# A change to a kernel

A Trainium2 kernel in raw Bass for eight cores. Each change is traced through the code before it is run; then its result is given, and at the end why.

## The inputs

From the reference program:

~~~python
kernel_name = 'mk_prb_d1_jaxref_1024_2b498a'
def setup_inputs(seed: int = 0):
    np.random.seed(seed)
    _w = jnp.asarray
    def _L0_attn_setup():
        import jax, jax.numpy as jnp
        import numpy as np
        B, S, D_IN, D_OUT = (4, 2048, 1024, 1024)
        key = jax.random.key(seed)
        ks = jax.random.split(key, 7)
        return {'X': jax.random.normal(ks[0], (B, S, D_IN), dtype=jnp.float32), 'Wq': jax.random.normal(ks[1], (D_IN, D_OUT), dtype=jnp.float32) * (1.0 / np.sqrt(D_IN)), 'bq': jax.random.normal(ks[2], (D_OUT,), dtype=jnp.float32) * 0.02, 'Wk': jax.random.normal(ks[3], (D_IN, D_OUT), dtype=jnp.float32) * (1.0 / np.sqrt(D_IN)), 'bk': jax.random.normal(ks[4], (D_OUT,), dtype=jnp.float32) * 0.02, 'Wv': jax.random.normal(ks[5], (D_IN, D_OUT), dtype=jnp.float32) * (1.0 / np.sqrt(D_IN)), 'bv': jax.random.normal(ks[6], (D_OUT,), dtype=jnp.float32) * 0.02}
    _L0_attn_in = _L0_attn_setup()
    def _L0_ffn_setup():
        import jax, jax.numpy as jnp
        import numpy as np
        EMB = 1024
        FF = 4 * EMB
        def _ternary(w):
            scale = jnp.maximum(jnp.mean(jnp.abs(w)), 1e-08)
            w_t = jnp.clip(jnp.round(w / scale), -1.0, 1.0)
            return w + jax.lax.stop_gradient(w_t - w)
        key = jax.random.key(seed)
        kx, k1, k2, kb1, kb2 = jax.random.split(key, 5)
        x = jax.random.normal(kx, (4, 2048, EMB), dtype=jnp.float32)
        lim1 = 1.0 / np.sqrt(EMB)
        lim2 = 1.0 / np.sqrt(FF)
        W1 = jax.random.uniform(k1, (FF, EMB), jnp.float32, -lim1, lim1)
        b1 = jax.random.uniform(kb1, (FF,), jnp.float32, -lim1, lim1)
        W2 = jax.random.uniform(k2, (EMB, FF), jnp.float32, -lim2, lim2)
        b2 = jax.random.uniform(kb2, (EMB,), jnp.float32, -lim2, lim2)
        return {'x': x, 'W1': W1, 'b1': b1, 'W2': W2, 'b2': b2}
    _L0_ffn_in = _L0_ffn_setup()
    _d = {
        "L0_attn_X": _L0_attn_in["X"],
        "L0_attn_Wq": _L0_attn_in["Wq"],
        "L0_attn_bq": _L0_attn_in["bq"],
        "L0_attn_Wk": _L0_attn_in["Wk"],
        "L0_attn_bk": _L0_attn_in["bk"],
        "L0_attn_Wv": _L0_attn_in["Wv"],
        "L0_attn_bv": _L0_attn_in["bv"],
        "L0_ffn_W1": _L0_ffn_in["W1"],
        "L0_ffn_b1": _L0_ffn_in["b1"],
        "L0_ffn_W2": _L0_ffn_in["W2"],
        "L0_ffn_b2": _L0_ffn_in["b2"],
    }
    _x0 = _d["L0_attn_X"]
    _d["L0_attn_X"] = jax.random.normal(jax.random.fold_in(jax.random.key(seed), 1), (16, 4096, 1024), dtype=_x0.dtype)
    del _x0
    return _d
~~~

## The kernel

This version passes the check below. Lines that stand in the diff are not repeated here, as marked.

~~~python
import numpy as np
import ml_dtypes
from contextlib import ExitStack
import concourse.bass as bass
import concourse.mybir as mybir
from concourse.bass_utils import run_bass_kernel_spmd
F32 = mybir.dt.float32
BF16 = mybir.dt.bfloat16
FP8 = mybir.dt.float8e4
AF = mybir.ActivationFunctionType
ALU = mybir.AluOpType
AX = mybir.AxisListType
D = 1024
FF = 4096
NJ = 8
NFT = 32
INV = 1.0 / 32.0
G = 8
NZ = 10
class Steps:
    def __init__(self, eng, sem):
        self.eng = eng
        self.sem = sem
        self.n = 0
    def mark(self, ins):
        ins.then_inc(self.sem, 1)
        self.n += 1
    def settle(self):
        self.eng.wait_ge(self.sem, self.n)
def build_program(nc, B, SEQ):
    NG = B * G
    NT = 4 * NG
    ROWS = B * SEQ
    assert SEQ == G * 512 and B == 2
    x_h = nc.dram_tensor("x", [ROWS, D], F32, kind="ExternalInput")
    wqt_h = nc.dram_tensor("wqt", [D, D], F32, kind="ExternalInput")
    wkt_h = nc.dram_tensor("wkt", [D, D], F32, kind="ExternalInput")
    wv_h = nc.dram_tensor("wv", [D, D], F32, kind="ExternalInput")
    w1t_h = nc.dram_tensor("w1t", [D, FF], F32, kind="ExternalInput")
    w2t_h = nc.dram_tensor("w2t", [FF, D], F32, kind="ExternalInput")
    bq_h = nc.dram_tensor("bq_l", [128, 8], F32, kind="ExternalInput")
    bk_h = nc.dram_tensor("bk_l", [128, 8], F32, kind="ExternalInput")
    b1_h = nc.dram_tensor("b1_l", [128, 32], F32, kind="ExternalInput")
    bv_h = nc.dram_tensor("bv_r", [1, D], F32, kind="ExternalInput")
    b2_h = nc.dram_tensor("b2_r", [1, D], F32, kind="ExternalInput")
    id_h = nc.dram_tensor("ident", [128, 128], BF16, kind="ExternalInput")
    tril_h = nc.dram_tensor("trilw", [128, 512], BF16, kind="ExternalInput")
    nmi_h = nc.dram_tensor("nm_init", [128, 32 * NZ], F32, kind="ExternalInput")
    zi_h = nc.dram_tensor("z_init", [128, 32 * NZ], F32, kind="ExternalInput")
    out_h = nc.dram_tensor("out", [ROWS, D], F32, kind="ExternalOutput")
    xs_h = nc.dram_tensor("xs", [G * 128, 4096], BF16, kind="Internal")
    ctx = ExitStack()
    def sb(name, shape, dt):
        return ctx.enter_context(nc.sbuf_tensor(name, shape, dt))
    def sem(name):
        return ctx.enter_context(nc.semaphore(name))
    xnt = sb("xnt", [128, G * 4096], BF16)
    w1s = sb("w1s", [128, NJ * FF], FP8)
    w2s = sb("w2s", [128, NFT * D], FP8)
    r1 = sb("r1", [128, 16384], BF16)
    r2 = sb("r2", [128, 9216], F32)
    r3 = sb("r3", [128, 2048], F32)
    b1l = sb("b1l", [128, 32], F32)
    bql = sb("bql", [128, 8], F32)
    bkl = sb("bkl", [128, 8], F32)
    bqb = sb("bqb", [128, 8], BF16)
    csb = sb("csb", [128, 8], F32)
    kap = sb("kap", [128, 1], F32)
    ident = sb("ident_sb", [128, 128], BF16)
    bst = sb("bst", [128, 4 * 12], F32)
    mv = sb("mv", [128, 4 * 2], F32)
    vpe = sb("vpe", [128, 4], F32)
    lnv = sb("lnv", [128, 4], F32)
    rstd = sb("rstd", [128, 4], F32)
    dd = sb("dd", [128, NT], F32)
    rr = sb("rr", [128, NT], F32)
    mrow = sb("mrow", [128, 32], F32)
    zrow = sb("zrow", [128, 32], F32)
    rz = sb("rz", [128, 32], F32)
    thr = sb("thr", [128, 4], F32)
    acc = sb("acc", [128, 64], F32)
    csum = sb("csum", [128, 2], F32)
    ones = sb("ones_sb", [128, 128], F32)
# ... lines 84 to 89 stand in the diff
    xld = r2[:, 0:4096]
    xnb = r2[:, 4096:6144].bitcast(BF16)
    stg = r2[:, 6144:9216]
    xo = r2[:, 0:5120]
    wv = r2[:, 5120:9216].bitcast(BF16)
    wbk = r3[:, 0:1024]
    trilw = r3[:, 1024:1280].bitcast(BF16)
    nm = r3[:, 1280:1280 + 32 * NZ]
    zc = r3[:, 1600:1600 + 32 * NZ]
    bvb = r3[:, 0:1024]
    b2b = r3[:, 1024:2048]
    ps = ctx.enter_context(nc.psum_tensor("ps", [128, 8 * 512], F32))
    def bank(b, w=512):
        return ps[:, b * 512:b * 512 + w]
# ... lines 104 to 112 stand in the diff
    d_wv = sem("d_wv")
    d_bb = sem("d_bb")
    d_xr = [sem(f"d_xr{i}") for i in range(8)]
    d_xo = [sem(f"d_xo{i}") for i in range(5)]
    d_out = [sem(f"d_out{i}") for i in range(5)]
    pe_t = sem("pe_t")
    pe_b = sem("pe_b")
    pe_a = sem("pe_a")
    pe_c = sem("pe_c")
    pe_q = sem("pe_q")
    pe_s = sem("pe_s")
    pe_r = sem("pe_r")
    pe_h = sem("pe_h")
# ... lines 126 to 131 stand in the diff
    a_q = sem("a_q")
    a_e = sem("a_e")
    a_abs = sem("a_abs")
    a_f = sem("a_f")
    a_h = sem("a_h")
    v_own = sem("v_own")
    v_bk = sem("v_bk")
    v_var = sem("v_var")
# ... lines 140 to 146 stand in the diff
    v_thr = sem("v_thr")
    v_w = sem("v_w")
    v_m = sem("v_m")
# ... lines 150 to 165 stand in the diff
            return w1t_h.ap()[j * 128:(j + 1) * 128, q * 1024:(q + 1) * 1024]
        return w2t_h.ap()[(k - 32) * 128:(k - 31) * 128, :]
    def w_dst(k):
# ... lines 169 to 200 stand in the diff
            sp.dma_start(xo[:, (k % 5) * 1024:(k % 5 + 1) * 1024], x_rows(q)).then_inc(d_xo[k % 5], 16)
        for k in range(5):
            load_xo(k)
        sp.wait_ge(v_fin, 2)
        sp.dma_start(bvb, bv_h.ap().to_broadcast([128, D])).then_inc(d_bb, 16)
        sp.dma_start(b2b, b2_h.ap().to_broadcast([128, D])).then_inc(d_bb, 16)
        for k in range(NT):
            q = 4 * order[k // 4] + k % 4
            sp.wait_ge(v_o, 2 * k + 2)
            sp.dma_start(out_h.ap()[q * 128:(q + 1) * 128, :], xo[:, (k % 5) * 1024:(k % 5 + 1) * 1024]
                         ).then_inc(d_out[k % 5], 16)
            if k % 4 == 3 and k // 4 < G:
                m = k // 4
                sp.wait_ge(pe_o, 2 * k + 2)
                sp.wait_ge(d_xs, 16 * G)
                sp.dma_start(xnt[:, m * 4096:(m + 1) * 4096], xs_h.ap()[m * 128:(m + 1) * 128, :]).then_inc(d_xr[m], 16)
            if k + 5 < NT:
                sp.wait_ge(d_out[k % 5], 16 * (k // 5 + 1))
                load_xo(k + 5)
# ... lines 220 to 243 stand in the diff
        for k in range(NT):
            gp.wait_ge(d_xo[k % 5], 16 * (k // 5 + 1))
            xt = xo[:, (k % 5) * 1024:(k % 5 + 1) * 1024]
            gp.tensor_tensor(xt, xt, b2b, ALU.add).then_inc(p_add, 1)
    def vector_prog(v):
# ... lines 249 to 258 stand in the diff
            own.settle()
            v.tensor_scalar(vpe[:], mv[:].rearrange("p (i k) -> p i k", k=2)[:, :, 1], 1e-5, None, ALU.add
                            ).then_inc(v_var, 1)
        def norm(n):
            v.wait_ge(a_rs, n + 1)
# ... lines 264 to 284 stand in the diff
                v.wait_ge(pe_t, q + 1)
                v.tensor_copy(slot[:, :, i * 128:(i + 1) * 128],
                              bank16(4 + q % 2).rearrange("p (j c) -> p j c", j=NJ)).then_inc(v_xt, 1)
        def term(n, m):
            b, g = divmod(n, G)
            c, qp = divmod(m - tb(n), 4)
            tile = 4 * g + qp
            w = 512 if c < g else (qp + 1) * 128
            src = bank(m % 4, w)
# ... lines 294 to 333 stand in the diff
            own.settle()
            own.mark(v.tensor_reduce(mrow[:], nm3, axis=AX.X, op=ALU.min))
            own.settle()
            v.tensor_tensor(nm3, nm3, mrow[:].unsqueeze(2).to_broadcast([128, 32, NZ]), ALU.subtract).then_inc(v_m, 1)
            v.wait_ge(a_f, b + 1)
            own.mark(v.tensor_tensor(zc, zc, nm, ALU.mult))
            own.settle()
            own.mark(v.tensor_reduce(zrow[:], zc3, axis=AX.X, op=ALU.add))
            own.settle()
            own.mark(v.reciprocal(rz[:], zrow[:]))
# ... lines 344 to 407 stand in the diff
        def rcol(k):
            c = 4 * order[k // 4] + k % 4
            return rr[:, c:c + 1]
        def xtile(k):
            return xo[:, (k % 5) * 1024:(k % 5 + 1) * 1024]
        def bias(k):
            v.wait_ge(p_add, k + 1)
            own.mark(v.scalar_tensor_tensor(xtile(k), bvb, rcol(k), xtile(k), ALU.mult, ALU.add))
        bias(0)
        for k in range(NT):
            v.wait_ge(pe_v, k + 1)
            own.settle()
            v.scalar_tensor_tensor(xtile(k), ps[:, 6 * 512:8 * 512], rcol(k), xtile(k), ALU.mult, ALU.add
                                   ).then_inc(v_v, 1)
            if k + 1 < NT:
                bias(k + 1)
            v.wait_ge(v_v, k + 1)
            for h in range(2):
                v.wait_ge(pe_o, 2 * k + h + 1)
                xh = xtile(k)[:, h * 512:(h + 1) * 512]
                v.tensor_tensor(xh, bank(2 * (k % 2) + h), xh, ALU.add).then_inc(v_o, 1)
    def scalar_prog(a):
        own = Steps(a, a_own)
        def rstds(n):
            a.wait_ge(v_var, n + 1)
            if n >= 1:
                a.wait_ge(v_xn, 4 * n)
            own.mark(a.activation(lnv[:], vpe[:], AF.Ln))
            own.settle()
            a.activation(rstd[:], lnv[:], AF.Exp, scale=-0.5).then_inc(a_rs, 1)
        def term(n, m):
            b, g = divmod(n, G)
            c, qp = divmod(m - tb(n), 4)
            w = 512 if c < g else (qp + 1) * 128
            col = (4 * g + qp) * NZ + (c if c < g else G)
            a.wait_ge(v_mx, m + 1)
# ... lines 444 to 495 stand in the diff
                a.wait_ge(pe_h, m + 1)
                a.activation(ht[:, f * 512:(f + 1) * 512], bank(4 + f % 2), AF.Gelu, bias=b1l[:, f:f + 1]).then_inc(a_h, 1)
    def tensor_prog(t):
        def transposes(n):
            for i in range(4):
                q = 4 * n + i
                t.wait_ge(v_xn, q + 1)
                if q >= 2:
                    t.wait_ge(v_xt, q - 1)
                for j in range(NJ):
                    k = t.transpose(bank16(4 + q % 2)[:, j * 128:(j + 1) * 128],
                                    xnb[:, i * 1024 + j * 128:i * 1024 + (j + 1) * 128], ident[:])
                k.then_inc(pe_t, 1)
        def queries(n):
            slot = (n % G) * 4096
# ... lines 511 to 516 stand in the diff
                    k = t.matmul(bank(6 + m % 2), aw[:, j * 1024 + e * 128:j * 1024 + (e + 1) * 128],
                                 xnt[:, slot + j * 512:slot + (j + 1) * 512], start=j == 0, stop=j == NJ - 1)
                k.then_inc(pe_q, 1)
        def scores(n, c):
            g = n % G
            for qp in range(4):
                m = tb(n) + 4 * c + qp
                w = 512 if c < g else (qp + 1) * 128
                if m >= 4:
                    t.wait_ge(a_e, m - 3)
                for j in range(NJ):
                    o = (n % 2) * 4096 + j * 512 + qp * 128
# ... lines 529 to 600 stand in the diff
            n = order[i]
            slot = (n % G) * 4096
            if n < G:
                t.wait_ge(d_xr[n], 16)
            for f in range(NFT):
                m = i * NFT + f
                if m >= 2:
                    t.wait_ge(a_h, m - 1)
                for j in range(NJ):
                    k = t.matmul(bank(4 + f % 2), w1s[:, j * FF + f * 128:j * FF + (f + 1) * 128],
                                 xnt[:, slot + j * 512:slot + (j + 1) * 512], start=j == 0, stop=j == NJ - 1)
                k.then_inc(pe_h, 1)
            for r in range(4):
                q = 4 * i + r
                if q == 0:
                    t.wait_ge(d_wv, 16)
                    t.wait_ge(a_e, tb(NG - 1) + 4 * G)
                else:
                    t.wait_ge(v_v, q)
                for h in range(2):
                    for j in range(NJ):
                        k = t.matmul(bank(6 + h), xnt[:, slot + j * 512 + r * 128:slot + j * 512 + (r + 1) * 128],
                                     wv[:, j * 1024 + h * 512:j * 1024 + (h + 1) * 512], start=j == 0, stop=j == NJ - 1)
                k.then_inc(pe_v, 1)
                if r == 0:
                    t.wait_ge(a_h, (i + 1) * NFT)
                for h in range(2):
                    if q >= 2:
                        t.wait_ge(v_o, 2 * (q - 2) + h + 1)
                    for f in range(NFT):
                        k = t.matmul(bank(2 * (q % 2) + h), ht[:, f * 512 + r * 128:f * 512 + (r + 1) * 128],
                                     w2s[:, f * 1024 + h * 512:f * 1024 + (h + 1) * 512], start=f == 0, stop=f == NFT - 1)
                    k.then_inc(pe_o, 1)
    blk = ctx.enter_context(nc.Block())
    blk.sync(sync_prog)
    blk.gpsimd(pool_prog)
    blk.vector(vector_prog)
    blk.scalar(scalar_prog)
    blk.tensor(tensor_prog)
    ctx.close()
    return nc
def _host_inputs(L0_attn_Wq, L0_attn_bq, L0_attn_Wk, L0_attn_bk, L0_attn_Wv, L0_attn_bv,
                 L0_ffn_W1, L0_ffn_b1, L0_ffn_W2, L0_ffn_b2):
    f32 = lambda a: np.ascontiguousarray(np.asarray(a, dtype=np.float32))
    trilw = np.ones((128, 512), dtype=ml_dtypes.bfloat16)
    trilw[:, 384:] = np.tril(np.ones((128, 128), dtype=ml_dtypes.bfloat16))
    nm_init = np.full((128, 32, NZ), 1e30, dtype=np.float32)
    z_init = np.zeros((128, 32, NZ), dtype=np.float32)
    for t in range(31):
        nm_init[:, t, NZ - 1] = 0.0
        z_init[:, t, NZ - 1] = 4096 - 128 * (t + 1)
    common = {
        "wqt": f32(np.asarray(L0_attn_Wq).T), "wkt": f32(np.asarray(L0_attn_Wk).T), "wv": f32(L0_attn_Wv),
        "w1t": f32(np.asarray(L0_ffn_W1).T), "w2t": f32(np.asarray(L0_ffn_W2).T),
        "bq_l": f32(np.asarray(L0_attn_bq).reshape(8, 128).T),
        "bk_l": f32(np.asarray(L0_attn_bk).reshape(8, 128).T),
        "b1_l": f32(np.asarray(L0_ffn_b1).reshape(32, 128).T),
        "bv_r": f32(np.asarray(L0_attn_bv).reshape(1, D)),
        "b2_r": f32(np.asarray(L0_ffn_b2).reshape(1, D)),
        "ident": np.eye(128, dtype=ml_dtypes.bfloat16),
        "trilw": trilw,
        "nm_init": nm_init.reshape(128, 32 * NZ),
        "z_init": z_init.reshape(128, 32 * NZ),
    }
    return common
def kernel(L0_attn_X, L0_attn_Wq, L0_attn_bq, L0_attn_Wk, L0_attn_bk,
           L0_attn_Wv, L0_attn_bv, L0_ffn_W1, L0_ffn_b1, L0_ffn_W2, L0_ffn_b2):
    NB, SEQ, _ = L0_attn_X.shape
    ncores = 8
    bpc = NB // ncores
    X = np.ascontiguousarray(np.asarray(L0_attn_X, dtype=np.float32)).reshape(NB * SEQ, D)
    common = _host_inputs(L0_attn_Wq, L0_attn_bq, L0_attn_Wk, L0_attn_bk, L0_attn_Wv,
                          L0_attn_bv, L0_ffn_W1, L0_ffn_b1, L0_ffn_W2, L0_ffn_b2)
    nc = bass.Bass("TRN2", target_bir_lowering=False)
    build_program(nc, bpc, SEQ)
    in_maps = []
    for c in range(ncores):
        m = dict(common)
        m["x"] = np.ascontiguousarray(X[c * bpc * SEQ:(c + 1) * bpc * SEQ, :])
        in_maps.append(m)
    res = run_bass_kernel_spmd(nc, in_maps, core_ids=list(range(ncores)))
    out = np.concatenate([np.asarray(r["out"]) for r in res.results], axis=0)
    return out.reshape(NB, SEQ, D)
~~~

## The check

Each version is built for the chip and then run in the instruction-level simulator with its race detector on. The run must end, and the outputs must be finite and agree with the reference within bounds. A version can fail by a data race, a semaphore race, a deadlock, NaN or inf, wrong values, a read of memory that it has not written, or a refusal by the build. The simulator fills memory that was never written with NaN and refuses most reads of bytes that still belong to an earlier tile.

## Change 1, to the kernel above

~~~diff
--- before.py
+++ after.py
@@ -84,6 +84,9 @@
     wq = w1s[:, 0:16384].bitcast(BF16)
     wk = w1s[:, 16384:32768].bitcast(BF16)
     bkb = w2s[:, 0:2048].bitcast(BF16)
+    wqf = xnt[:, 16384:32768].bitcast(F32)
+    wkf = [xnt[:, 8192:16384].bitcast(F32), w2s[:, 16384:32768].bitcast(F32)]
+    absb = w2s[:].bitcast(F32)
     aw = r1[:, 0:8192]
     qt = r1[:, 8192:16384]
     ht = r1
@@ -104,9 +107,11 @@
     def bank16(b):
         return ps[:, b * 512:(b + 1) * 512].bitcast(BF16)
     d_c = sem("d_c")
-    d_wq = [sem(f"d_wq{i}") for i in range(2)]
-    d_wk = [sem(f"d_wk{i}") for i in range(4)]
-    d_x = [sem(f"d_x{i}") for i in range(4)]
+    d_b = sem("d_b")
+    d_wq = [sem(f"d_wq{i}") for i in range(8)]
+    d_wk = [sem(f"d_wk{i}") for i in range(16)]
+    d_x = [sem(f"d_x{i}") for i in range(7)]
+    d_abs = [sem(f"d_abs{i}") for i in range(8)]
     d_stg = [sem(f"d_stg{i}") for i in range(3)]
     d_xs = sem("d_xs")
     d_ini = [sem("d_ini0"), sem("d_ini1")]
@@ -126,6 +131,8 @@
     pe_v = sem("pe_v")
     pe_o = sem("pe_o")
     a_own = sem("a_own")
+    a_wq = sem("a_wq")
+    a_dot = sem("a_dot")
     a_rs = sem("a_rs")
     a_a = sem("a_a")
     a_c = sem("a_c")
@@ -140,7 +147,8 @@
     v_xn = sem("v_xn")
     v_xt = sem("v_xt")
     v_wbk = sem("v_wbk")
-    v_dot = sem("v_dot")
+    v_wk = sem("v_wk")
+    v_kap = sem("v_kap")
     v_a = sem("v_a")
     v_mx = sem("v_mx")
     v_cs = sem("v_cs")
@@ -150,16 +158,20 @@
     v_fin = sem("v_fin")
     v_v = sem("v_v")
     v_o = sem("v_o")
+    p_wk = sem("p_wk")
+    p_dot = sem("p_dot")
     p_add = sem("p_add")
     def tb(n):
         b, g = divmod(n, G)
         return b * 4 * 36 + 2 * g * (g + 1)
-    def abs_tiles(m):
-        lo, hi = tb(1), tb(7)
-        return [k for k in range(64) if lo + k * (hi - 4 - lo) // 64 == m]
-    def tern_tiles(m):
-        lo, hi = tb(7) + 4, tb(15) + 24
-        return [k for k in range(64) if lo + k * (hi - lo) // 64 == m]
+    abs_terms = {}
+    for k in range(32):
+        abs_terms.setdefault(k * (tb(5) - 4) // 32, []).append(k)
+        abs_terms.setdefault(tb(5) + k * (tb(8) - tb(5) - 6) // 32, []).append(32 + k)
+    tern_terms = {}
+    tern_span = list(range(tb(5) + 1, tb(8) - 2)) + list(range(tb(11), tb(16) - 6))
+    for k in range(64):
+        tern_terms.setdefault(tern_span[k * len(tern_span) // 64], []).append(k)
     def w_src(k):
         if k < 32:
             j, q = divmod(k, 4)
@@ -169,32 +181,67 @@
         return w1s[:, k * 1024:(k + 1) * 1024] if k < 32 else w2s[:, (k - 32) * 1024:(k - 31) * 1024]
     def x_rows(q):
         return x_h.ap()[q * 128:(q + 1) * 128, :]
+    def x_slot(q):
+        return q % 7 if q < 28 else (q - 28) % 4
+    def x_use(q):
+        return q // 7 + 1 if q < 28 else 4 + (q - 28) // 4 + 1
+    def x_tile(q):
+        o = x_slot(q) * 1024 if x_slot(q) < 4 else 6144 + (x_slot(q) - 4) * 1024
+        return r2[:, o:o + 1024]
+    def ln_of(n):
+        g = n % G
+        if n + 3 < NG and n not in (G - 2, G - 1):
+            return [(n + 3, min(4, 4 * g + 4), min(8, 4 * g + 4))]
+        if n == G - 2:
+            return [(G + 1, 12, None)]
+        if n == G - 1:
+            return [(G + 1, None, 6), (G + 2, 20, 24)]
+        return []
+    def dots_in(n):
+        at = []
+        for m, _, kn in ln_of(n):
+            if kn is not None:
+                for i in range(4):
+                    k = kn + 4 + 2 * i
+                    if k < 4 * (n % G) + 4 and not (n == G - 1 and m == G + 2):
+                        at.append((4 * m + i, k))
+        return at
+    def dots_late(n):
+        early = [q for q, _ in dots_in(n)]
+        return [4 * m + i for m, _, kn in ln_of(n) if kn is not None for i in range(4) if 4 * m + i not in early]
+    A_REST = [(6, 0, 6), (7, 0, 7), (0, 1, 0), (1, 1, 1), (2, 1, 2), (3, 1, 3), (4, 1, 6), (5, 1, 7), (6, 1, 0), (7, 1, 1)]
     order = list(range(G, NG)) + list(range(G))
     def sync_prog(sp):
         def load_x(n):
-            for i in range(4):
-                q = 4 * n + i
-                if q >= 4:
-                    sp.wait_ge(v_dot, q - 3)
-                sp.dma_start(xld[:, i * 1024:(i + 1) * 1024], x_rows(q)).then_inc(d_x[i], 16)
-        load_x(0)
-        for dst, src in ((ident[:], id_h.ap()), (bql[:], bq_h.ap()), (bkl[:], bk_h.ap()), (b1l[:], b1_h.ap()),
-                         (trilw, tril_h.ap())):
-            sp.dma_start(dst, src).then_inc(d_c, 16)
+            for q in range(4 * n, 4 * n + 4):
+                if q >= 7:
+                    sp.wait_ge(a_dot, q - 7 + 1 if q < 32 else q - 4 + 1)
+                sp.dma_start(x_tile(q), x_rows(q)).then_inc(d_x[x_slot(q)], 16)
+        def keep(n):
+            sp.wait_ge(v_xt, 4 * n + 4)
+            sp.dma_start(xs_h.ap()[n * 128:(n + 1) * 128, :], xnt[:, n * 4096:(n + 1) * 4096]).then_inc(d_xs, 16)
+        for o in range(8):
+            sp.dma_start(wqf[:, o * 1024:(o + 1) * 1024], wqt_h.ap()[o * 128:(o + 1) * 128, :]).then_inc(d_wq[o], 16)
+        for o in range(8):
+            sp.dma_start(wkf[o // 4][:, (o % 4) * 1024 + 512:(o % 4) * 1024 + 1024],
+                         wkt_h.ap()[o * 128:(o + 1) * 128, 512:1024]).then_inc(d_wk[8 + o], 16)
         sp.dma_start(nm, nmi_h.ap()).then_inc(d_ini[0], 16)
         sp.dma_start(zc, zi_h.ap()).then_inc(d_ini[1], 16)
         load_x(1)
+        load_x(2)
+        keep(0)
+        keep(1)
+        load_x(3)
         for n in range(NG):
-            if n < G:
-                sp.wait_ge(v_xt, 4 * n + 4)
-                sp.dma_start(xs_h.ap()[n * 128:(n + 1) * 128, :], xnt[:, n * 4096:(n + 1) * 4096]).then_inc(d_xs, 16)
-            if n + 2 < NG:
-                load_x(n + 2)
+            if n + 2 < G:
+                keep(n + 2)
             if n == G - 1:
                 sp.wait_ge(v_fin, 1)
                 sp.dma_start(nm, nmi_h.ap()).then_inc(d_ini[0], 16)
                 sp.dma_start(zc, zi_h.ap()).then_inc(d_ini[1], 16)
-        sp.wait_ge(v_dot, NT)
+            if n + 4 < NG:
+                load_x(n + 4)
+        sp.wait_ge(a_dot, NT)
         sp.wait_ge(pe_t, NT)
         def load_xo(k):
             q = 4 * order[k // 4] + k % 4
@@ -220,24 +267,59 @@
         for s in range(5):
             sp.wait_ge(d_out[s], 16 * ((NT - 1 - s) // 5 + 1))
     def pool_prog(gp):
-        for i in range(2):
-            gp.dma_start(wq[:, i * 4096:(i + 1) * 4096].rearrange("p (o c) -> p o c", o=4),
-                         wqt_h.ap()[i * 512:(i + 1) * 512, :].rearrange("(o p) c -> p o c", p=128)).then_inc(d_wq[i], 16)
-        for i in range(4):
-            gp.dma_start(wk[:, i * 2048:(i + 1) * 2048].rearrange("p (o c) -> p o c", o=2),
-                         wkt_h.ap()[i * 256:(i + 1) * 256, :].rearrange("(o p) c -> p o c", p=128)).then_inc(d_wk[i], 16)
-        for k in range(128):
+        def products(n):
+            for i in range(4):
+                q = 4 * n + i
+                gp.wait_ge(v_xn, q + 1)
+                gp.tensor_tensor(x_tile(q), xnb[:, i * 1024:(i + 1) * 1024], wbk, ALU.mult).then_inc(p_dot, 1)
+        def load_abs(k):
+            if k >= 8:
+                gp.wait_ge(a_abs, k - 7)
+            s = (k + 1) % 8
+            gp.dma_start(absb[:, s * 1024:(s + 1) * 1024], w_src(k)).then_inc(d_abs[k % 8], 16)
+        def load_tern(k):
             if k >= 3:
-                if k - 3 < 64:
-                    gp.wait_ge(a_abs, k - 2)
-                else:
-                    gp.wait_ge(v_w, k - 3 - 63)
-            else:
-                gp.wait_ge(d_wk[3], 16)
-            gp.dma_start(stg[:, (k % 3) * 1024:(k % 3 + 1) * 1024], w_src(k % 64)).then_inc(d_stg[k % 3], 16)
+                gp.wait_ge(v_w, k - 2)
+            gp.dma_start(stg[:, (k % 3) * 1024:(k % 3 + 1) * 1024], w_src(k)).then_inc(d_stg[k % 3], 16)
+        for dst, src in ((bql[:], bq_h.ap()), (bkl[:], bk_h.ap())):
+            gp.dma_start(dst, src).then_inc(d_b, 16)
+        for q in range(4):
+            gp.dma_start(x_tile(q), x_rows(q)).then_inc(d_x[q], 16)
+        for dst, src in ((ident[:], id_h.ap()), (b1l[:], b1_h.ap()), (trilw, tril_h.ap())):
+            gp.dma_start(dst, src).then_inc(d_c, 16)
+        for o in range(8):
+            gp.wait_ge(d_wk[8 + o], 16)
+            gp.tensor_copy(wk[:, o * 1024 + 512:(o + 1) * 1024],
+                           wkf[o // 4][:, (o % 4) * 1024 + 512:(o % 4) * 1024 + 1024]).then_inc(p_wk, 1)
+        gp.wait_ge(p_wk, 8)
+        gp.wait_ge(v_wk, 8)
+        for k in range(7):
+            load_abs(k)
+        gp.wait_ge(v_wbk, 2)
+        products(0)
+        gp.wait_ge(pe_c, 2)
+        load_abs(7)
+        products(1)
+        products(2)
+        for n in range(NG):
+            if n == 5:
+                gp.wait_ge(a_dot, 28)
+                for k in range(3):
+                    load_tern(k)
+            for k in range(4 * (n % G) + 5):
+                for m, _, kn in ln_of(n):
+                    if k == kn:
+                        products(m)
+                if k < 4 * (n % G) + 4:
+                    for i in abs_terms.get(tb(n) + k, []):
+                        if i + 8 < 64:
+                            load_abs(i + 8)
+                    for i in tern_terms.get(tb(n) + k, []):
+                        if i + 3 < 64:
+                            load_tern(i + 3)
         gp.wait_ge(v_w, 64)
         gp.wait_ge(pe_t, NT)
-        gp.wait_ge(v_dot, NT)
+        gp.wait_ge(a_dot, NT)
         gp.dma_start(wv.rearrange("p (j c) -> p j c", j=NJ),
                      wv_h.ap().rearrange("(j p) c -> p j c", p=128)).then_inc(d_wv, 16)
         gp.wait_ge(d_bb, 32)
@@ -249,10 +331,10 @@
         own = Steps(v, v_own)
         def stats(n):
             for i in range(4):
-                v.wait_ge(d_x[i], 16 * (n + 1))
+                q = 4 * n + i
+                v.wait_ge(d_x[x_slot(q)], 16 * x_use(q))
                 for h in range(2):
-                    own.mark(v.bn_stats(bst[:, i * 12 + h * 6:i * 12 + h * 6 + 6],
-                                        xld[:, i * 1024 + h * 512:i * 1024 + (h + 1) * 512]))
+                    own.mark(v.bn_stats(bst[:, i * 12 + h * 6:i * 12 + h * 6 + 6], x_tile(q)[:, h * 512:(h + 1) * 512]))
             own.settle()
             for i in range(4):
                 own.mark(v.bn_aggr(mv[:, 2 * i:2 * i + 2], bst[:, i * 12:(i + 1) * 12]))
@@ -264,21 +346,16 @@
             for i in range(4):
                 if n >= 1:
                     v.wait_ge(pe_t, 4 * (n - 1) + i + 1)
-                    v.wait_ge(v_dot, 4 * (n - 1) + i + 1)
-                v.tensor_scalar(xnb[:, i * 1024:(i + 1) * 1024], xld[:, i * 1024:(i + 1) * 1024], mv[:, 2 * i:2 * i + 1],
+                    v.wait_ge(p_dot, 4 * (n - 1) + i + 1)
+                v.tensor_scalar(xnb[:, i * 1024:(i + 1) * 1024], x_tile(4 * n + i), mv[:, 2 * i:2 * i + 1],
                                 rstd[:, i:i + 1], ALU.subtract, ALU.mult).then_inc(v_xn, 1)
-        def dots(n):
-            for i in range(4):
-                q = 4 * n + i
-                v.wait_ge(v_xn, q + 1)
-                v.scalar_tensor_tensor(xld[:, i * 1024:(i + 1) * 1024], xnb[:, i * 1024:(i + 1) * 1024], 1.0, wbk,
-                                       ALU.bypass, ALU.mult, accum_out=dd[:, q:q + 1]).then_inc(v_dot, 1)
-            v.wait_ge(v_dot, 4 * n + 4)
-            own.mark(v.tensor_scalar(dd[:, 4 * n:4 * n + 4], dd[:, 4 * n:4 * n + 4], kap[:, 0:1], None, ALU.add))
         def evac_t(n):
             g = n % G
             if n >= G:
                 v.wait_ge(d_xs, 16 * (g + 1))
+            elif n >= 2:
+                v.wait_ge(a_wq, 8)
+                v.wait_ge(p_wk, 8)
             slot = xnt[:, g * 4096:(g + 1) * 4096].rearrange("p (j c) -> p j c", j=NJ)
             for i in range(4):
                 q = 4 * n + i
@@ -294,40 +371,37 @@
             v.wait_ge(pe_s, m + 1)
             col = tile * NZ + (c if c < g else G)
             if c == g:
+                v.wait_ge(a_dot, 4 * n + qp + 1)
                 own.mark(v.scalar_tensor_tensor(src, src, dd[:, 4 * n + qp:4 * n + qp + 1], trilw[:, 512 - w:512],
                                                 ALU.add, ALU.mult))
                 own.settle()
             v.reduce_max(nm[:, col:col + 1], src, axis=AX.X, negate=True).then_inc(v_mx, 1)
         def ternary(k):
-            n = 64 + k
-            src = stg[:, (n % 3) * 1024:(n % 3 + 1) * 1024]
+            src = stg[:, (k % 3) * 1024:(k % 3 + 1) * 1024]
             w = k // 32
-            v.wait_ge(d_stg[n % 3], 16 * (n // 3 + 1))
+            v.wait_ge(d_stg[k % 3], 16 * (k // 3 + 1))
             own.mark(v.tensor_scalar(w_dst(k), src, thr[:, 2 * w + 1:2 * w + 2], None, ALU.is_lt,
                                  saturate=False))
             own.settle()
             v.scalar_tensor_tensor(w_dst(k), src, thr[:, 2 * w:2 * w + 1], w_dst(k), ALU.is_gt, ALU.subtract,
                                    saturate=False
                                    ).then_inc(v_w, 1)
-        def thresholds():
-            v.wait_ge(a_abs, 64)
-            for w in range(2):
-                v.reduce_sum(csum[:, w:w + 1], acc[:, 32 * w:32 * w + 32], axis=AX.X).then_inc(v_cs, 1)
-            v.wait_ge(pe_r, 1)
+        def thresholds(w):
+            v.wait_ge(a_abs, 32 * w + 32)
+            v.reduce_sum(csum[:, w:w + 1], acc[:, 32 * w:32 * w + 32], axis=AX.X).then_inc(v_cs, 1)
+            v.wait_ge(pe_r, w + 1)
             nw = float(FF * D)
-            for w in range(2):
-                own.mark(v.tensor_scalar(thr[:, 2 * w:2 * w + 1], bank(4)[:, w:w + 1], 0.5 / nw, 0.5e-8, ALU.mult, ALU.max))
-            own.settle()
-            for w in range(2):
-                v.tensor_scalar(thr[:, 2 * w + 1:2 * w + 2], thr[:, 2 * w:2 * w + 1], -1.0, None, ALU.mult
-                                ).then_inc(v_thr, 1)
-            v.wait_ge(v_thr, 2)
+            own.mark(v.tensor_scalar(thr[:, 2 * w:2 * w + 1], bank(4, 1), 0.5 / nw, 0.5e-8, ALU.mult, ALU.max))
+            own.settle()
+            v.tensor_scalar(thr[:, 2 * w + 1:2 * w + 2], thr[:, 2 * w:2 * w + 1], -1.0, None, ALU.mult).then_inc(v_thr, 1)
+            v.wait_ge(v_thr, w + 1)
         def final(b):
             nm3 = nm.rearrange("p (t k) -> p t k", k=NZ)
             zc3 = zc.rearrange("p (t k) -> p t k", k=NZ)
             last = tb(b * G + G - 1) + 4 * G
             v.wait_ge(v_mx, last)
             v.wait_ge(a_e, last)
+            v.wait_ge(a_dot, (b + 1) * 32)
             own.settle()
             own.mark(v.tensor_tensor(nm3[:, :, 0:G], nm3[:, :, 0:G],
                                      dd[:, b * 32:b * 32 + 32].unsqueeze(2).to_broadcast([128, 32, G]), ALU.subtract))
@@ -344,64 +418,57 @@
             own.settle()
             v.tensor_tensor(rr[:, b * 32:b * 32 + 32], zrow[:], rz[:], ALU.mult).then_inc(v_fin, 1)
         own.mark(v.memset(ones[:], 1.0))
-        stats(0)
-        v.wait_ge(d_c, 16 * 5)
+        v.wait_ge(d_b, 32)
         own.mark(v.tensor_copy(bqb[:], bql[:]))
         v.tensor_copy(bkb.rearrange("p (o m) -> p o m", o=NJ), bkl[:].unsqueeze(2).to_broadcast([128, NJ, 128])
                       ).then_inc(v_bk, 1)
+        for o in range(8):
+            v.wait_ge(d_wk[o], 16)
+            v.tensor_copy(wk[:, o * 1024:o * 1024 + 512], wkf[o // 4][:, (o % 4) * 1024:(o % 4) * 1024 + 512]
+                          ).then_inc(v_wk, 1)
+        stats(0)
+        v.wait_ge(pe_b, 2)
+        for h in range(2):
+            v.tensor_scalar(wbk[:, h * 512:(h + 1) * 512], bank(6 + h), INV, None, ALU.mult).then_inc(v_wbk, 1)
+        v.wait_ge(pe_a, 6)
+        v.tensor_scalar(aw[:, 5 * 1024:5 * 1024 + 512], bank(5), INV, None, ALU.mult).then_inc(v_a, 1)
         norm(0)
         evac_t(0)
-        v.wait_ge(pe_b, 2)
-        for h in range(2):
-            own.mark(v.tensor_scalar(wbk[:, h * 512:(h + 1) * 512], bank(6 + h), INV, None, ALU.mult))
-        own.mark(v.tensor_scalar(kap[:], bank(5, 1), INV, None, ALU.mult))
-        own.settle()
-        v.tensor_copy(mrow[:, 0:1], kap[:]).then_inc(v_wbk, 1)
-        dots(0)
         stats(1)
+        v.wait_ge(pe_c, 2)
+        v.tensor_scalar(kap[:], bank(3, 1), INV / D, None, ALU.mult).then_inc(v_kap, 1)
         norm(1)
-        for h in range(2):
-            for dt in range(1, 8, 2):
-                v.wait_ge(pe_a, 8 * h + dt + 1)
-                v.tensor_scalar(aw[:, dt * 1024 + h * 512:dt * 1024 + (h + 1) * 512], bank(dt), INV, None, ALU.mult
-                                ).then_inc(v_a, 1)
         evac_t(1)
-        dots(1)
+        stats(2)
+        norm(2)
+        v.wait_ge(d_c, 16 * 3)
         v.wait_ge(d_ini[0], 16)
         for n in range(NG):
             g = n % G
-            off = 4 * g
             if n == G:
                 v.wait_ge(d_ini[0], 32)
-            for k in range(off + 5):
-                if n != G - 1 and n + 2 < NG:
-                    if k == min(2, off):
-                        stats(n + 2)
-                    if k == min(4, off):
-                        norm(n + 2)
-                    if k == off and n != G - 2:
-                        evac_t(n + 2)
-                if n == G - 1:
-                    if k == 8:
-                        evac_t(G)
-                        dots(G)
-                        stats(G + 1)
-                    if k == 10:
-                        norm(G + 1)
-                    if k == 20:
-                        evac_t(G + 1)
-                if k == off + 4:
+            for k in range(4 * g + 5):
+                if k == 0 and n + 2 < NG and n not in (G - 2, G - 1):
+                    evac_t(n + 2)
+                if n == G - 1 and k == 4:
+                    evac_t(G)
+                if n == G - 1 and k == 16:
+                    evac_t(G + 1)
+                for m, ks, kn in ln_of(n):
+                    if k == ks:
+                        stats(m)
+                    if k == kn:
+                        norm(m)
+                if k == 4 * g + 4:
                     break
                 term(n, tb(n) + k)
-                for t in tern_tiles(tb(n) + k):
-                    ternary(t)
-            if n == G - 2:
-                thresholds()
-            elif n == G - 1:
-                dots(G + 1)
+                for i in tern_terms.get(tb(n) + k, []):
+                    ternary(i)
+            if n == 4:
+                thresholds(0)
+            if n == G - 1:
                 final(0)
-            elif n + 2 < NG:
-                dots(n + 2)
+                thresholds(1)
         final(1)
         v.wait_ge(d_bb, 32)
         v.wait_ge(v_fin, 2)
@@ -444,52 +511,70 @@
             a.activation(bank(m % 4, w), bank(m % 4, w), AF.Exp, bias=nm[:, col:col + 1], accum_out=zc[:, col:col + 1]
                          ).then_inc(a_e, 1)
         def absolute(k):
-            src = stg[:, (k % 3) * 1024:(k % 3 + 1) * 1024]
-            a.wait_ge(d_stg[k % 3], 16 * (k // 3 + 1))
+            s = (k + 1) % 8
+            src = absb[:, s * 1024:(s + 1) * 1024]
+            a.wait_ge(d_abs[k % 8], 16 * (k // 8 + 1))
             a.activation(src, src, AF.Abs, accum_out=acc[:, k:k + 1]).then_inc(a_abs, 1)
-        def queries(n):
+        def dot(q):
+            a.wait_ge(p_dot, q + 1)
+            a.activation(x_tile(q), x_tile(q), AF.Identity, bias=kap[:, 0:1], accum_out=dd[:, q:q + 1]).then_inc(a_dot, 1)
+        def queries(n, late):
             for e in range(8):
                 m = 8 * n + e
                 a.wait_ge(pe_q, m + 1)
                 a.activation(qt[:, (n % 2) * 4096 + e * 512:(n % 2) * 4096 + (e + 1) * 512], bank(6 + m % 2), AF.Identity,
                              bias=csb[:, e:e + 1]).then_inc(a_q, 1)
+                if e % 2 == 1 and e // 2 < len(late):
+                    dot(late[e // 2])
+        for o in range(8):
+            a.dma_start(wkf[o // 4][:, (o % 4) * 1024:(o % 4) * 1024 + 512], wkt_h.ap()[o * 128:(o + 1) * 128, 0:512]
+                        ).then_inc(d_wk[o], 16)
+        for o in range(8):
+            a.wait_ge(d_wq[o], 16)
+            a.activation(wq[:, o * 1024:(o + 1) * 1024], wqf[:, o * 1024:(o + 1) * 1024], AF.Copy).then_inc(a_wq, 1)
         rstds(0)
+        for i in range(5):
+            a.wait_ge(pe_a, i + 1)
+            a.activation(aw[:, i * 1024:i * 1024 + 512], bank(i), AF.Copy, scale=INV).then_inc(a_a, 1)
+        for i in range(10):
+            dt, h, b = A_REST[i]
+            a.wait_ge(pe_a, 6 + i + 1)
+            a.activation(aw[:, dt * 1024 + h * 512:dt * 1024 + (h + 1) * 512], bank(b), AF.Copy, scale=INV
+                         ).then_inc(a_a, 1)
+        a.wait_ge(pe_c, 1)
+        a.activation(csb[:], bank(2, 8), AF.Copy, scale=INV).then_inc(a_c, 1)
         rstds(1)
-        for h in range(2):
-            for dt in range(0, 8, 2):
-                a.wait_ge(pe_a, 8 * h + dt + 1)
-                a.activation(aw[:, dt * 1024 + h * 512:dt * 1024 + (h + 1) * 512], bank(dt), AF.Copy, scale=INV
-                             ).then_inc(a_a, 1)
-        a.wait_ge(pe_c, 1)
-        a.activation(csb[:], bank(0, 8), AF.Copy, scale=INV).then_inc(a_c, 1)
         a.wait_ge(a_c, 1)
-        queries(0)
-        queries(1)
+        a.wait_ge(v_kap, 1)
+        queries(0, [0, 1, 2, 3])
+        rstds(2)
+        queries(1, [4, 5, 6, 7])
         a.wait_ge(d_ini[1], 16)
         for n in range(NG):
             g = n % G
-            off = 4 * g
             if n == G:
                 a.wait_ge(d_ini[1], 32)
-            for k in range(off + 5):
-                if n != G - 1 and n + 2 < NG and k == min(2, off):
-                    rstds(n + 2)
-                if n == G - 1 and k == 8:
-                    rstds(G + 1)
-                if k == off + 4:
+            for k in range(4 * g + 5):
+                for m, ks, _ in ln_of(n):
+                    if k == ks:
+                        rstds(m)
+                if k == 4 * g + 4:
                     break
                 term(n, tb(n) + k)
-                for t in abs_tiles(tb(n) + k):
-                    absolute(t)
-            if n == G - 1:
-                queries(G)
-                queries(G + 1)
-            elif n != G - 2 and n + 2 < NG:
-                queries(n + 2)
+                for i in abs_terms.get(tb(n) + k, []):
+                    absolute(i)
+                for q, kd in dots_in(n):
+                    if kd == k:
+                        dot(q)
             if g == G - 1:
                 b = n // G
                 a.wait_ge(v_m, b + 1)
                 a.activation(nm, nm, AF.Exp, scale=-1.0).then_inc(a_f, 1)
+            if n == G - 1:
+                queries(G, dots_late(n))
+                queries(G + 1, [])
+            elif n != G - 2 and n + 2 < NG:
+                queries(n + 2, ([8, 9, 10, 11] if n == 0 else []) + dots_late(n))
         for i in range(NG):
             for f in range(NFT):
                 m = i * NFT + f
@@ -511,6 +596,12 @@
             t.wait_ge(v_xt, 4 * n + 4)
             for e in range(8):
                 m = 8 * n + e
+                if e == 4 and n == 0:
+                    transposes(1)
+                if e == 4 and n in (6, G):
+                    w = 0 if n == 6 else 1
+                    t.wait_ge(v_cs, w + 1)
+                    t.matmul(bank(4, 1), ones[:], csum[:, w:w + 1], start=True, stop=True).then_inc(pe_r, 1)
                 if m >= 2:
                     t.wait_ge(a_q, m - 1)
                 for j in range(NJ):
@@ -529,72 +620,71 @@
                     k = t.matmul(bank(m % 4, w), qt[:, o:o + 128], xnt[:, c * 4096 + j * 512:c * 4096 + j * 512 + w],
                                  start=j == 0, stop=j == NJ - 1)
                 k.then_inc(pe_s, 1)
-        t.wait_ge(d_c, 16 * 5)
-        transposes(0)
         t.wait_ge(v_bk, 1)
-        t.wait_ge(v_xt, 4)
-        for i in range(2):
-            t.wait_ge(d_wq[i], 16)
-        for h in range(2):
-            for o in range(NJ):
+        for o in range(NJ):
+            t.wait_ge(a_wq, o + 1)
+            t.wait_ge(v_wk, o + 1)
+            for h in range(2):
                 k = t.matmul(bank(6 + h), bkb[:, o * 128:(o + 1) * 128], wq[:, o * 1024 + h * 512:o * 1024 + (h + 1) * 512],
                              start=o == 0, stop=o == NJ - 1)
-        k.then_inc(pe_b, 1)
-        for o in range(NJ):
-            k = t.matmul(bank(5, 1), bkb[:, o * 128:(o + 1) * 128], bqb[:, o:o + 1], start=o == 0, stop=o == NJ - 1)
-        k.then_inc(pe_b, 1)
-        for o in range(NJ):
-            if o % 2 == 0:
-                t.wait_ge(d_wk[o // 2], 16)
-            for dt in range(8):
-                if o == 0 and dt == 5:
-                    t.wait_ge(v_wbk, 1)
+                if o == NJ - 1:
+                    k.then_inc(pe_b, 1)
+            for dt in range(6):
                 k = t.matmul(bank(dt), wq[:, o * 1024 + dt * 128:o * 1024 + (dt + 1) * 128], wk[:, o * 1024:o * 1024 + 512],
                              start=o == 0, stop=o == NJ - 1)
                 if o == NJ - 1:
                     k.then_inc(pe_a, 1)
-        for dt in range(8):
-            if dt % 2 == 0:
-                t.wait_ge(a_a, dt // 2 + 1)
+        t.wait_ge(p_wk, 8)
+        for i in range(10):
+            dt, h, b = A_REST[i]
+            if i < 2:
+                t.wait_ge(v_wbk, i + 1)
+            elif i < 6:
+                t.wait_ge(a_a, i - 1)
             else:
-                t.wait_ge(v_a, dt // 2 + 1)
+                t.wait_ge(a_a, 5 + i - 6 + 1)
             for o in range(NJ):
-                k = t.matmul(bank(dt), wq[:, o * 1024 + dt * 128:o * 1024 + (dt + 1) * 128],
-                             wk[:, o * 1024 + 512:o * 1024 + 1024], start=o == 0, stop=o == NJ - 1)
+                k = t.matmul(bank(b), wq[:, o * 1024 + dt * 128:o * 1024 + (dt + 1) * 128],
+                             wk[:, o * 1024 + h * 512:o * 1024 + (h + 1) * 512], start=o == 0, stop=o == NJ - 1)
             k.then_inc(pe_a, 1)
-        t.wait_ge(a_a, 5)
+            if i == 7:
+                t.wait_ge(d_c, 16 * 3)
+                t.wait_ge(v_a, 1)
+                t.wait_ge(a_a, 5)
+                transposes(0)
+        t.wait_ge(a_a, 5 + 5 + 1)
         for e in range(8):
             for o in range(NJ):
-                k = t.matmul(bank(0)[:, e:e + 1], wk[:, o * 1024 + e * 128:o * 1024 + (e + 1) * 128], bqb[:, o:o + 1],
+                k = t.matmul(bank(2)[:, e:e + 1], wk[:, o * 1024 + e * 128:o * 1024 + (e + 1) * 128], bqb[:, o:o + 1],
                              start=o == 0, stop=o == NJ - 1)
         k.then_inc(pe_c, 1)
-        t.wait_ge(a_a, 8)
-        t.wait_ge(v_a, 8)
-        transposes(1)
+        for o in range(NJ):
+            k = t.matmul(bank(3, 1), bkb[:, o * 128:(o + 1) * 128], bqb[:, o:o + 1], start=o == 0, stop=o == NJ - 1)
+        k.then_inc(pe_c, 1)
+        t.wait_ge(a_a, 15)
         queries(0)
         queries(1)
         t.wait_ge(a_c, 1)
+        t.wait_ge(v_kap, 1)
         for n in range(NG):
             g = n % G
-            t.wait_ge(a_q, 8 * n + 8)
             for c in range(g + 1):
+                if c == 0 and n + 2 < NG and n not in (G - 2, G - 1):
+                    if n + 2 >= 7:
+                        t.wait_ge(v_thr, 1 if n < G else 2)
+                    transposes(n + 2)
                 if n == G - 1:
-                    if c == 2:
+                    if c == 1:
                         transposes(G)
-                    if c == 5:
+                    if c == 4:
                         transposes(G + 1)
-                elif n != G - 2 and n + 2 < NG and c == g:
-                    transposes(n + 2)
+                if c == 0:
+                    t.wait_ge(a_q, 8 * n + 8)
                 scores(n, c)
-            if n == G - 2:
-                t.wait_ge(v_cs, 2)
-                t.wait_ge(v_xt, 4 * G)
-                t.matmul(bank(4)[:, 0:2], ones[:], csum[:, 0:2], start=True, stop=True).then_inc(pe_r, 1)
-                t.wait_ge(v_thr, 2)
-            elif n == G - 1:
+            if n == G - 1:
                 queries(G)
                 queries(G + 1)
-            elif n + 2 < NG:
+            elif n != G - 2 and n + 2 < NG:
                 queries(n + 2)
         t.wait_ge(v_w, 64)
         for i in range(NG):
~~~

### Trace

1. Hunks in order.
- Aliases: `wqf` is xnt groups 4 to 7 as fp32. `wkf` is xnt groups 2 and 3 plus the upper half of w2s. `absb` is all of w2s.
- Semaphores: `d_b`, 8 `d_wq`, 16 `d_wk`, 7 `d_x`, 8 `d_abs`, `a_wq`, `a_dot`, `v_wk`, `v_kap`, `p_wk`, `p_dot`. `v_dot` goes.
- Helpers: `abs_terms`, `tern_terms`, `x_slot`, `x_use`, `x_tile` (seven x tiles, four from q=28), `ln_of`, `dots_in`, `dots_late`, `A_REST`.
- Sync: fp32 weight loads, `load_x` gated by `a_dot`, `keep`.
- Pool: small loads, casts of half of wk, `products`, weight streams.
- Vector: stats and norm on `x_tile`, dots removed, thresholds split per weight, new prologue.
- Scalar: wk loads, wq casts, `dot`, new prologue, queries with `late`.
- Tensor: new order in banks 0 to 7, and `pe_r` split in two.

2. Aliases, before first use. `bkb` covers bytes 0 to 2047 of w2s and `wkf[1]` bytes 16384 to 32767, so they are disjoint. `load_abs(k)` for k=0..6 fills slots 1 to 7 after `gp.wait_ge(p_wk, 8)` and `gp.wait_ge(v_wk, 8)`, so both casts have read `wkf[1]`. Slot 0, over `bkb`, is filled by k=7 after `gp.wait_ge(pe_c, 2)`, behind the last matmul that reads `bkb`. xnt groups 2 and up are written by `evac_t(n)` only after `a_wq` 8 and `p_wk` 8. The vector engine's own casts precede that and are known complete through its wait for `pe_b` 2, since tensor waits `v_wk` 8 before the matmuls that raise `pe_b`; the Pool's wait on them does not matter there. The aliases hold.

3. First matmuls. The tensor queue waits `v_bk` 1, then `a_wq` o+1 and `v_wk` o+1. At o=7, `pe_b` reaches 2 and `pe_a` reaches 6. Eight banks each hold one open group, so no `start` clears another group's bits; the Trainium skill's PSUM page limits that clear to one bank. `bqb` is written before the `v_bk` increment on the same queue. It is marked on `v_own`, while tensor waits only for the later instruction. bqb is first read for `pe_c`, after vector's two settles in `stats(0)`, whose results reach tensor through `v_wbk`. That orders it.

4. A remainder. i=0 and i=1 wait `v_wbk` 1 and 2 for banks 6 and 7. i=2..5 wait `a_a` 1..4 for banks 0..3. i=6 waits `a_a` 6 and reuses bank 6 after its copy. i=7 waits 7, i=8 waits 8 for bank 0, and i=9 waits 9 for bank 1. After i=7, `transposes(0)` uses banks 4 and 5 once `a_a` 5 and `v_a` 1 have freed them. It needs `v_xn` 1..4 from `norm(0)`, which needs only `a_rs` 1. Scalar issues `rstds(0)` before its A copies, and that waits `v_var` 1 from `stats(0)`. `stats(0)` reads tiles 0..3, which the Pool queue loads without any wait. This part advances. c in bank 2 waits `a_a` 11, and 5+6 copies include the (2,1) copy's bank 2 read, which is copy 5+5=10. kappa in bank 3 reads after copy 11, which is (3,1). Both banks are free.

5. Question: can `load_x(1)` complete before anything that depends on it? Its lines are `for q in range(4 * n, 4 * n + 4):` and `if q >= 7: sp.wait_ge(a_dot, q - 7 + 1 ...)`. With n=1, q=4, 5, 6 go to slots 4, 5, 6 at once. q=7 goes to slot 0, still held by tile 0, and waits `a_dot` 1.
The only increment of `a_dot` is in `dot(q)` on scalar, and the first call is `queries(0, [0, 1, 2, 3])` at e=1.

6. What stands before that call on scalar: `rstds(0)`, five copies, ten copies, the `csb` copy, then `rstds(1)`, then waits on `a_c` and `v_kap`, then `queries(0, ...)`. `rstds(1)` begins with `a.wait_ge(v_var, n + 1)`, that is `v_var` 2.
`v_var` 2 comes from `stats(1)` on vector. That loops over q=4..7 and for q=7 executes `v.wait_ge(d_x[0], 16 * 2)`, since `x_slot(7)` is 0 and `x_use(7)` is 2. `d_x[0]` reaches 16 from the Pool's tile 0. The second 16 is the load of q=7, which sync has not issued.

7. The cycle is therefore: sync at q=7 waits `a_dot` 1; scalar must pass `rstds(1)` before `dot(0)`; `rstds(1)` waits `v_var` 2; vector in `stats(1)` waits for tile 7; tile 7 waits for sync. Could another path raise `d_x[0]`? The Pool loads only q=0..3, one per semaphore, so no. Could `dot(0)` run earlier? Scalar's waits hold its stream in program order, and no other `dot` call precedes. Besides, `dot(0)` also needs `kap`, written on vector after `stats(1)`: `v.tensor_scalar(kap[:], bank(3, 1), ...)` follows that call, so `v_kap` closes the same circle a second time. No schedule breaks it.

8. A second place, `late` in `queries`: `if e % 2 == 1 and e // 2 < len(late)` reaches indices 0..3 only. At n=0 the list is `[8, 9, 10, 11] + dots_late(0)`. `dots_in(0)` is empty because kn=4 gives k=8, not below 4, so `dots_late(0)` is 12..15 and the list has eight entries. Dots 12..15 are never issued. Then q=19 would wait `a_dot` 13, whose thirteenth increment would be `dot(16)`, which needs group 4 normalised and hence tile 19. This is a second deadlock, later than the first.

9. Ternary and abs. The span has 81+114=195 entries, so k=0..26 falls in the first part and all k≥32 after `thresholds(1)`. `thresholds(1)` waits `a_abs` 64, so `absb` is dead before w2s is overwritten. Those bytes are safe, though never reached.

10. Weighing: steps 5 to 7 give a certain circular wait in the prologue between sync, scalar and vector, on every schedule. Step 8 gives another later. Nothing before the prologue stop shows an unordered access or an illegal operand among the printed lines. The forecast is that the run stops with sync waiting for `a_dot` 1, scalar for `v_var` 2 and vector for `d_x[0]` 32.

Verdict before the run: it deadlocks (chance of passing: 3 in 100).

### Result

The version deadlocked.

~~~text
DeadlockException: Deadlock detected!
simulate(): machine quiescent with 5 timeline(s) still parked — deadlock:
  Core 0: DVE waits for SP, SP waits for ACT, ACT waits for DVE.
  Core 0: DVE is stuck at I-1091 (EventSemaphore, just before kernel.py:337): d_x0 (Sem126) is 16 and must be >= 32. SP I-68 (DMACopy, kernel.py:219) would add 16, but comes 1 instruction after I-67, where SP is stuck; 11 more instructions would add to it.
  Core 0: SP is stuck at I-67 (EventSemaphore, just before kernel.py:219): a_dot (Sem179) is 0 and must be >= 1. ACT I-3495 (Activation, kernel.py:520) would add 1, but comes 12 instructions after I-3483, where ACT is stuck; 59 more instructions would add to it.
  Core 0: ACT is stuck at I-3483 (EventSemaphore, just before kernel.py:502): v_var (Sem190) is 1 and must be >= 2. DVE I-1100 (TensorScalarPtr, kernel.py:342) would add 1, but comes 9 instructions after I-1091, where DVE is stuck; 14 more instructions would add to it.
  Core 0: PL is stuck at I-532 (EventSemaphore, just before kernel.py:274): v_xn (Sem191) is 4 and must be >= 5. DVE I-1106 (TensorScalarPtr, kernel.py:350) would add 1, but comes 15 instructions after I-1091, where DVE is stuck; 59 more instructions would add to it.
  Core 0: PE is stuck at I-5976 (EventSemaphore, just before kernel.py:608): a_q (Sem183) is 0 and must be >= 1. ACT I-3491 (Activation, kernel.py:525) would add 1, but comes 8 instructions after I-3483, where ACT is stuck; 127 more instructions would add to it.
~~~

## Trying a fix

Steps 5 to 7 found it: `d_x0` 16 of 32, `a_dot` 0 of 1 and `v_var` 1 of 2 are its three arms. The slip recurs: tile 11 needs `dot(4)` before `rstds(2)`, tile 15 needs `dot(8)` before `rstds(3)`. Step 8's dropped dots are mended too.

~~~diff
--- before.py
+++ after.py
@@ -435,7 +435,7 @@
         norm(0)
         evac_t(0)
-        stats(1)
         v.wait_ge(pe_c, 2)
         v.tensor_scalar(kap[:], bank(3, 1), INV / D, None, ALU.mult).then_inc(v_kap, 1)
+        stats(1)
         norm(1)
         evac_t(1)
@@ -544,10 +544,13 @@
         a.wait_ge(pe_c, 1)
         a.activation(csb[:], bank(2, 8), AF.Copy, scale=INV).then_inc(a_c, 1)
-        rstds(1)
         a.wait_ge(a_c, 1)
         a.wait_ge(v_kap, 1)
-        queries(0, [0, 1, 2, 3])
+        dot(0)
+        rstds(1)
+        queries(0, [1, 2, 3])
+        queries(1, [4, 5, 6, 7])
         rstds(2)
-        queries(1, [4, 5, 6, 7])
+        for q in range(8, 12):
+            dot(q)
         a.wait_ge(d_ini[1], 16)
         for n in range(NG):
@@ -575,5 +578,5 @@
                 queries(G + 1, [])
             elif n != G - 2 and n + 2 < NG:
-                queries(n + 2, ([8, 9, 10, 11] if n == 0 else []) + dots_late(n))
+                queries(n + 2, dots_late(n))
         for i in range(NG):
             for f in range(NFT):
~~~

`kap` needs only `pe_c` 2, so `dot(0)` frees tile 7's slot before `rstds(1)`. Dots 0 to 7 precede `rstds(2)`, dots 8 to 11 precede `rstds(3)`, and every late list now holds at most four. Dot order stays 0 to 63. From group 3 on, each needed dot precedes its `rstds`. The remaining risk is a race or a wrong value in the change that the deadlock hid; the recount finds none. Chance of passing: 77 in 100.

The patched version stopped with an error in the simulator.

~~~text
RuntimeError: Attempt to update semaphore #126 d_x0 but it's being used by a software dma
~~~

### A second try, on top of the first

The first try's deadlock is gone: `d_x0`, stuck at 16 before, now gets its second update, and an error that the stop hid shows. Semaphore 126, `d_x0`, is owned by a software DMA. The change loads tiles 0 to 3 from the Pool queue with `then_inc(d_x[q], 16)`; `load_x` on sync then uses the same semaphore for tile 7, the first tile back in slot 0. Tiles 8 to 10 would do the same to `d_x1` to `d_x3`. A repair can keep the two kinds of DMA on separate semaphores. Four new ones for the Pool's loads keep their queue as the change set it. Sync's counts in slots 0 to 3 then drop by one: tile 7 is use 1, tile 28 use 4, while tile 11 in slot 4 stays use 2. No other printed semaphore mixes the two.

~~~diff
--- before.py
+++ after.py
@@ -112,4 +112,5 @@
     d_wk = [sem(f"d_wk{i}") for i in range(16)]
     d_x = [sem(f"d_x{i}") for i in range(7)]
+    d_xp = [sem(f"d_xp{i}") for i in range(4)]
     d_abs = [sem(f"d_abs{i}") for i in range(8)]
     d_stg = [sem(f"d_stg{i}") for i in range(3)]
@@ -185,5 +186,5 @@
         return q % 7 if q < 28 else (q - 28) % 4
     def x_use(q):
-        return q // 7 + 1 if q < 28 else 4 + (q - 28) // 4 + 1
+        return (q + 3) // 7 if q < 28 else 4 + (q - 28) // 4
     def x_tile(q):
         o = x_slot(q) * 1024 if x_slot(q) < 4 else 6144 + (x_slot(q) - 4) * 1024
@@ -285,5 +286,5 @@
             gp.dma_start(dst, src).then_inc(d_b, 16)
         for q in range(4):
-            gp.dma_start(x_tile(q), x_rows(q)).then_inc(d_x[q], 16)
+            gp.dma_start(x_tile(q), x_rows(q)).then_inc(d_xp[q], 16)
         for dst, src in ((ident[:], id_h.ap()), (b1l[:], b1_h.ap()), (trilw, tril_h.ap())):
             gp.dma_start(dst, src).then_inc(d_c, 16)
@@ -333,5 +334,8 @@
             for i in range(4):
                 q = 4 * n + i
-                v.wait_ge(d_x[x_slot(q)], 16 * x_use(q))
+                if q < 4:
+                    v.wait_ge(d_xp[q], 16)
+                else:
+                    v.wait_ge(d_x[x_slot(q)], 16 * x_use(q))
                 for h in range(2):
                     own.mark(v.bn_stats(bst[:, i * 12 + h * 6:i * 12 + h * 6 + 6], x_tile(q)[:, h * 512:(h + 1) * 512]))
~~~

Each `d_x` now belongs to sync's loads alone and each `d_xp` to one Pool load. The count `(q + 3) // 7` gives 1 for tiles 4 to 10, 2 for 11 to 17, 3 for 18 to 24 and 4 for 25 to 27; tiles 28 to 31 give 4. Only `stats` waits on these. Four more semaphores should fit. What remains is a race or wrong value later in the run, which this early error may still hide. Chance of passing: 77 in 100.

The patched version passed the check.

The run confirms the patched version in the simulator, not on a chip. It cures both faults. No run tested singly the move of `rstds(2)`, the early dots 8 to 11 or the shorter `late` list. The patch orders more than the cycle asks: all of `stats(1)` now waits for `kap`, though tile 7 alone needs `dot(0)`; of the four early dots, `rstds(3)` needs only `dot(8)`. For the semaphores, sync could instead load tiles 0 to 3; that was not run. In the second try, "now gets its second update" is wrong: the update was attempted and refused. "the recount finds none" was wrong: `d_x0` was refused.

## Why change 1 failed

Two rules decide. From the code and the first message: each engine runs its stream in program order, so a cycle of waits never ends. From the second message, read with the code: a semaphore that a software DMA uses may not be updated by a hardware DMA. The Trainium skill's DMA page makes a DMA from the Pool queue a software one and a DMA from SP a hardware one.

The starting kernel kept clear of both. `dots(0)` stood before `stats(1)` on Vector itself, and sync issued every load on `d_x`, in `load_x`.

A chip would hang on the cycle too: the Trainium skill's page on debugging hangs names unsatisfiable semaphore waits as a cause, and no timing breaks this one. That was not run. Nor do the runs show what a chip would do with the shared `d_x0`; the load of tile 7 is issued only after tile 0 has landed and been used.

The trace in hindsight. The forecast was right: the version deadlocked at the three waits named. Steps 5 to 7 decided it, and they hold. The list in step 6 leaves out the wk loads and the wq casts, which need nothing from the cycle.

Step 8 named another deadlock that the run never reached; its count of eight entries in `late` agrees with the code. The trace missed two between: tile 11 waits for a dot behind `rstds(2)`, and tile 15 for one behind `rstds(3)`. The patched version orders all of these.

The trace also missed that the Pool and sync share four x semaphores, though step 6 sets the two loads side by side. The deadlock came first and hid this. The pass is consistent with the closing of the doubts in step 9, and no deciding step rested on left-out lines.

To carry over. When work that frees a ring slot moves to another engine, list what that engine must pass before each release, and check that no such wait needs the tile that takes the slot so freed. When some of the loads move to another queue, check that no semaphore is left to both kinds of DMA.
